# A change to a kernel

A Trainium2 kernel in raw Bass. Each change is traced through the code before it is run; then its result is given, and at the end why.

## The inputs

From the reference program:

~~~python
kernel_name = 'mk_gnn_preln_d4_gnn_r32_a43a1d'
~~~

The reference program's inputs, by name, type and shape:

~~~text
x: float32 [3125, 128]
src: int32 [53125]
dst: int32 [53125]
edge_type_50: int32 [53125]
L0_gnn_W_l: float32 [128, 128]
L0_gnn_b_l: float32 [128]
L0_gnn_W_r: float32 [128, 128]
L0_gnn_gamma: float32 [128]
L0_gnn_beta: float32 [128]
L1_gnn_W1: float32 [4, 128, 128]
L1_gnn_W2: float32 [4, 128, 128]
L1_gnn_Wroot: float32 [4, 128, 128]
L1_gnn_broot: float32 [4, 128]
L1_gnn_Wd: float32 [128, 4]
L2_gnn_Wl1: float32 [128, 128]
L2_gnn_bl1: float32 [128]
L2_gnn_Wr1: float32 [128, 128]
L2_gnn_Wl2: float32 [128, 128]
L2_gnn_bl2: float32 [128]
L2_gnn_Wr2: float32 [128, 128]
L2_gnn_bn_gamma: float32 [128]
L2_gnn_bn_beta: float32 [128]
L2_gnn_bn_mean: float32 [128]
L2_gnn_bn_var: float32 [128]
L3_gnn_bases: float32 [4, 128, 128]
L3_gnn_comps: float32 [50, 4]
L3_gnn_alpha: float32 [50, 1]
~~~

## The kernel

This version passes the check below. Parts that the changes do not touch are left out, as marked.

~~~python
import concourse.bass as bass
from concourse import mybir
from contextlib import ExitStack
F32 = mybir.dt.float32
BF16 = mybir.dt.bfloat16
F16 = mybir.dt.float16
I32 = mybir.dt.int32
ALU = mybir.AluOpType
ACT = mybir.ActivationFunctionType
AX = mybir.AxisListType
N = 3125
D = 128
E = 53125
B = 125
NB = N // B
TC = E // B
ET = 128
TILES = (E + NB * ET) // ET
REC = 6
SC = 17
# ... lines 21 to 23 left out
WC = TC // WCH
NREL = 50
NBAS = 4
BANK = 512
CH = [(c, min(BANK, N - c)) for c in range(0, N, BANK)]
AW = N + 1
XF = NB * D
BN_EPS = 1e-5
GS = 8
MID = 1562
def chainer(eng, s):
    n = [0]
    def link(ins):
        n[0] += 1
        ins.then_inc(s, 1)
        eng.wait_ge(s, n[0])
    return link
def build(nc, x, src, dst, etype, table, wmat, wcol, wrow, out):
    ctx = ExitStack()
    with ctx:
        def sb(name, shape, dt):
            return ctx.enter_context(nc.sbuf_tensor(name, shape, dt))
        def sem(name):
            return ctx.enter_context(nc.semaphore(name))
# ... lines 48 to 55 left out
        A = sb("A", [128, NB * AW], F16)
        R1 = sb("R1", [128, XF], F32)
        R2 = sb("R2", [128, XF], F32)
        P = sb("P", [128, 3 * XF], BF16)
        W = sb("W", [128, 12 * D], F32)
        ident = sb("ident", [128, 128], F32)
        iota = W[:, 0:128]
# ... lines 63 to 68 left out
        small = sb("small", [128, 160], F32)
        atb = sb("atb", [128, 3 * 500 + 126], F16)
        ones16 = sb("ones16", [128, 128], BF16)
        PS = ctx.enter_context(nc.psum_tensor("PS", [128, 8 * BANK], F32))
# ... lines 73 to 78 left out
        def carve(n):
            at[0] += n
            return AF[:, at[0] - n:at[0]]
# ... lines 82 to 103 left out
        with nc.Block() as block:
            @block.sync
            def _(sp):
                for k, a in enumerate((src, dst, etype)):
                    sp.dma_start(e_i[0:B, k * TC:(k + 1) * TC], a.rearrange("(p t) -> p t", t=TC)).then_inc(s_i, 16)
                sp.dma_start(tab[0:B, :], table[0:1, :].broadcast_to((B, NREL * 5))).then_inc(s_tab, 16)
                sp.dma_start(nodes(R1), rows(x)).then_inc(s_x0, 16)
                sp.wait_ge(s_fill, 3)
                sp.dma_start(d_list.rearrange("(p j) r -> p (j r)", p=ET), fills[:, :]).then_inc(s_filled, 16)
                sp.wait_ge(s_filled, 16)
            @block.gpsimd
            def _(pool):
                nc.gpsimd.iota(iota[:, :], [[1, 128]], base=0, channel_multiplier=0,
                               allow_small_or_imprecise_dtypes=True).then_inc(s_iota, 1)
                nc.gpsimd.iota(icol[:, :], [[0, 1]], base=0, channel_multiplier=1,
                               allow_small_or_imprecise_dtypes=True).then_inc(s_iota, 1)
                nc.gpsimd.memset(fills[:, :], 0.0).then_inc(s_fill, 1)
                pool.wait_ge(s_fill, 1)
                nc.gpsimd.memset(fills.rearrange("p (j r) -> p j r", r=REC)[:, :, 1:2], 200.0).then_inc(s_fill, 1)
                nc.gpsimd.memset(ones16[:, :], 1.0).then_inc(s_fill, 1)
            @block.vector
            def _(dve):
# ... lines 126 to 151 left out
                v.tensor_tensor(Hv, hif[f, :].unsqueeze(2).broadcast_to((B, TC, NB)),
                                iota[f, 0:NB].unsqueeze(1).broadcast_to((B, TC, NB)), ALU.is_equal).then_inc(s_H, 1)
# ... lines 154 to 173 left out
                for c in range(STEPS):
# ... lines 175 to 177 left out
                    ins = v.tensor_tensor(r, ps, incl[:, c * SC:(c + 1) * SC, :], ALU.add)
# ... lines 179 to 205 left out
            def _(act):
                TOTv = TOT[0:B, :].rearrange("p (b t) -> p t b", b=NB)
                for c in range(STEPS):
                    act.wait_ge(s_tot, c + 1)
                    ps = PS[0:B, (c % 4) * BANK:(c % 4) * BANK + SC * NB].rearrange("p (t b) -> p t b", b=NB)
                    nc.scalar.copy(TOTv[:, c * SC:(c + 1) * SC, :], ps).then_inc(s_tote, 1)
        s_w, s_ring, s_sa, s_sb2, s_step, s_v2, s_var, s_std, s_h0 = (
            sem(n) for n in ("weights_ready", "ring_ready", "scattered_a", "scattered_b", "scatter_step", "vec2", "var_ready", "std_ready", "h0_out"))
        s_acc = sem("weight_step")
        def layernorm(dve, link, s_var, s_std):
# ... lines 216 to 224 left out
            v.tensor_scalar(var, var, 1.0 / D, 1e-5, ALU.mult, ALU.add).then_inc(s_var, 1)
# ... lines 226 to 242 left out
        with nc.Block() as block:
            @block.vector
            def _(dve):
                v = nc.vector
                recv = rec[0:B, :].rearrange("p (t r) -> p t r", r=REC)
                for c in range(WCH):
                    tc = typf[0:B, c * WC:(c + 1) * WC]
                    with dve.Fori(0, NREL) as r:
                        base = 2 * NREL * c
                        v.tensor_scalar(mask[0:B, 0:WC], tc, iota[0:B, bass.ds(r, 1)], None, ALU.is_equal).then_inc(s_acc, 1)
                        dve.wait_ge(s_acc, r * 2 + (base + 1))
                        for b in range(NBAS):
                            w = recv[:, c * WC:(c + 1) * WC, 2 + b]
                            ins = v.scalar_tensor_tensor(w, mask[0:B, 0:WC], tab[0:B, bass.ds(r * NBAS + b, 1)], w, ALU.mult, ALU.add)
                        ins.then_inc(s_acc, 1)
                        dve.wait_ge(s_acc, r * 2 + (base + 2))
                    dve.sem_inc(s_w, 1)
                link = chainer(dve, s_v2)
# ... lines 261 to 263 left out
                dve.sem_inc(s_w, 1)
            @block.sync
            def _(sp):
                sp.wait_ge(s_w, WCH + 1)
                sp.dma_start(rows(d_h), nodes(R1)).then_inc(s_h0, 16)
                sp.wait_ge(s_h0, 16)
            @block.scalar
            def _(act):
                def fill_ring(i, first, half):
                    lo, hi = (0, SCA) if half == 0 else (SCA, SC)
                    if not first:
                        act.wait_ge((s_sa, s_sb2)[half], i * (16 * (hi - lo)))
                    nc.scalar.copy(posring[0:B, lo:hi], posi[0:B, bass.ds(i * SC + lo, hi - lo)])
                    nc.scalar.copy(recring[0:B, lo * REC:hi * REC],
                                   rec[0:B, bass.ds(i * (SC * REC) + lo * REC, (hi - lo) * REC)]).then_inc(s_ring, 1)
                per = STEPS // WCH
                for c in range(WCH):
# ... lines 281 to 283 left out
                        fill_ring(0, True, 1)
                    with act.Fori(max(c * per, 1), (c + 1) * per) as i:
                        fill_ring(i, False, 0)
                        fill_ring(i, False, 1)
                act_sqrt(act, s_var, s_std)
            @block.gpsimd
            def _(pool):
                with pool.Fori(0, STEPS) as i:
                    for k in range(SC):
                        if k in (0, SCA):
                            pool.wait_ge(s_ring, i * 2 + (1 if k == 0 else 2))
                            pool.sem_inc(s_step, 1)
                        pool.indirect_dma_start(
                            d_list[:, :], bass.IndirectOffsetOnAxis(ap=posring[0:B, k:k + 1], axis=0),
# ... lines 298 to 313 stand in the diff
                sp.dma_start(staged[:, :], d_list.rearrange("(p j) r -> p (j r)", p=ET)).then_inc(s_l, 16)
            @block.gpsimd
            def _(pool):
                nc.gpsimd.iota(inode[:, :], [[1, AW]], base=-MID, channel_multiplier=0,
                               allow_small_or_imprecise_dtypes=True).then_inc(s_cons, 1)
                nc.gpsimd.memset(zero16[:, :], 0.0).then_inc(s_cons, 1)
# ... lines 320 to 370 stand in the diff
            def _(pe):
                def row(b, first, last):
                    for c, w in CH:
                        mm = nc.tensor.matmul(PS[:, c:c + w], ones16[0:B, :], A[0:B, bass.ds(b * AW + c, w)], start=first, stop=last)
                    return mm
                row(0, True, False)
                with pe.Fori(1, NB - 1) as b:
                    row(b, False, False)
                row(NB - 1, False, True).then_inc(s_cd, 1)
            @block.vector
            def _(dve):
# ... lines 382 to 388 stand in the diff
                v.tensor_scalar(pos, cs, 0.0, None, ALU.is_gt).then_inc(s_c4, 1)
                dve.wait_ge(s_a4, 1)
                dve.wait_ge(s_c4, 1)
                link(v.reciprocal(dinv[0:B, :], dinv[0:B, :]))
                link(v.tensor_tensor(dinv[0:B, :], dinv[0:B, :], pos, ALU.mult))
                dve.wait_ge(s_cd, 1)
                for c, w in CH:
                    v.tensor_scalar(R1[0:1, c:c + w], PS[0:1, c:c + w], 1.0, None, ALU.max)
                    ins = v.tensor_scalar(R2[0:1, c:c + w], PS[0:1, c:c + w], 1.0, None, ALU.min)
                link(ins)
                v.reciprocal(R1[0:1, 0:N], R1[0:1, 0:N]).then_inc(s_c4, 1)
            @block.scalar
            def _(act):
                act.wait_ge(s_c4, 1)
                nc.scalar.activation(dinv[0:B, :], small[0:B, 0:NB], ACT.Sqrt).then_inc(s_a4, 1)
            @block.sync
            def _(sp):
                sp.wait_ge(s_c4, 2)
                sp.dma_start(d_invs.rearrange("b p -> p b"), small[0:B, NB:2 * NB],
                             allow_slow_non_contiguous=True).then_inc(s_st4, 16)
                sp.dma_start(d_invd, R1[0:1, 0:N]).then_inc(s_st4, 16)
                sp.dma_start(d_ind, R2[0:1, 0:N]).then_inc(s_st4, 16)
                sp.wait_ge(s_st4, 48)
# ... lines 412 to 414 left out
        def load_and_transpose(tag, h_src, w_src, nw):
            s_hin, s_win, s_t, s_te = (sem(f"{n}_{tag}") for n in ("h_in", "w_in", "hT_psum", "hT_sbuf"))
            with nc.Block() as block:
                @block.sync
                def _(sp):
                    if h_src is not None:
                        sp.dma_start(nodes(R1), rows(h_src)).then_inc(s_hin, 16)
                    if nw:
                        sp.dma_start(W[:, 0:nw], w_src).then_inc(s_win, 16)
                        sp.wait_ge(s_win, 16)
                @block.tensor
                def _(pe):
                    if h_src is not None:
                        pe.wait_ge(s_hin, 16)
                    for g, n in GROUPS:
                        for b in range(g, g + n):
                            t = nc.tensor.transpose(PS[:, g // GB * BANK + (b - g) * B:g // GB * BANK + (b - g + 1) * B],
                                                    nodes(R1)[:, b, :], ident[0:B, 0:B])
                        t.then_inc(s_t, 1)
                @block.scalar
                def _(act):
                    for k, (g, n) in enumerate(GROUPS):
                        act.wait_ge(s_t, k + 1)
                        nc.scalar.copy(R2[:, g * B:(g + n) * B], PS[:, k * BANK:k * BANK + n * B]).then_inc(s_te, 1)
                    act.wait_ge(s_te, len(GROUPS))
        def aggregate(tag):
            s_inv, s_m, s_me = (sem(f"{n}_{tag}") for n in ("inv_in", "sum_psum", "mean_ready"))
            with nc.Block() as block:
                @block.sync
                def _(sp):
                    sp.dma_start(R1[:, 0:N], d_invd.broadcast_to((128, N))).then_inc(s_inv, 16)
                @block.tensor
                def _(pe):
                    def row(b, first, last):
                        for p in range(3):
                            for c, w in CH:
                                mm = nc.tensor.matmul(PS[:, c:c + w], P[0:B, bass.ds(b * D + p * XF, D)],
# ... lines 452 to 459 left out
                def _(dve):
                    dve.wait_ge(s_inv, 16)
                    dve.wait_ge(s_m, 1)
                    for c, w in CH:
                        nc.vector.tensor_tensor(R1[:, c:c + w], PS[:, c:c + w], R1[:, c:c + w], ALU.mult).then_inc(s_me, 1)
                    dve.wait_ge(s_me, len(CH))
# ... lines 466 to 468 left out
        s_c0, s_p0, s_e0, s_v0, s_var0, s_std0, s_hn, s_t0, s_x1i, s_x1, s_x1o, s_ln1, s_lv1, s_ls1 = (
            sem(n) for n in ("cols_in", "lin_psum", "lin_sbuf", "vec5", "bn_var", "bn_std", "bn_done", "y0_psum", "x_again",
                             "x1_ready", "x1_out", "ln1_chain", "ln1_var", "ln1_std"))
        with nc.Block() as block:
            @block.sync
            def _(sp):
                sp.dma_start(cols[:, 0:8], wcol).then_inc(s_c0, 16)
                sp.wait_ge(s_p0, len(CH))
                sp.dma_start(nodes(R1), rows(x)).then_inc(s_x1i, 16)
                sp.wait_ge(s_x1, 1)
                sp.dma_start(rows(d_x), nodes(R1)).then_inc(s_x1o, 16)
            @block.tensor
            def _(pe):
                for c, w in CH:
                    nc.tensor.matmul(PS[:, c:c + w], W[:, 0:D], R1[:, c:c + w], start=True, stop=False)
                    nc.tensor.matmul(PS[:, c:c + w], W[:, D:2 * D], R2[:, c:c + w], start=False, stop=True).then_inc(s_p0, 1)
                pe.wait_ge(s_hn, 1)
                for g, n in GROUPS:
                    for b in range(g, g + n):
                        t = nc.tensor.transpose(PS[0:B, g // GB * BANK + (b - g) * D:g // GB * BANK + (b - g + 1) * D],
                                                PF[:, b * B:(b + 1) * B], ident[:, :])
                    t.then_inc(s_t0, 1)
            @block.scalar
            def _(act):
                act.wait_ge(s_c0, 16)
                for k, (c, w) in enumerate(CH):
                    act.wait_ge(s_p0, k + 1)
                    nc.scalar.activation(PF[:, c:c + w], PS[:, c:c + w], ACT.Identity, bias=cols[:, 0:1]).then_inc(s_e0, 1)
                act.wait_ge(s_var0, 1)
                nc.scalar.activation(cols[:, 9:10], cols[:, 9:10], ACT.Sqrt).then_inc(s_std0, 1)
                act_sqrt(act, s_lv1, s_ls1)
            @block.vector
            def _(dve):
                v = nc.vector
                link = chainer(dve, s_v0)
                dve.wait_ge(s_e0, len(CH))
# ... lines 505 to 510 left out
                v.tensor_scalar(cols[:, 9:10], cols[:, 9:10], 1.0 / N, BN_EPS, ALU.mult, ALU.add).then_inc(s_var0, 1)
# ... lines 512 to 517 left out
                dve.sem_inc(s_hn, 1)
# ... lines 519 to 523 left out
                dve.sem_inc(s_x1, 1)
# ... lines 525 to 535 left out
        s_id16 = sem("ident16_made")
        for q0, groups in SETS:
            s_at, s_ate, s_m2, s_i2, s_m2e, s_atu = (
                sem(f"{n}_{q0}") for n in ("at_psum", "at_sbuf", "sum2_psum", "inv2_in", "mean2", "at_used"))
            Q = len(groups)
            with nc.Block() as block:
                @block.tensor
                def _(pe):
# ... lines 544 to 549 left out
                    def products(db, q, first, last):
                        for k in range(3):
                            mm = nc.tensor.matmul(PS[:, q * BANK:q * BANK + groups[q][1] * B], P[0:B, bass.ds(db * D + k * XF, D)],
# ... lines 553 to 584 left out
                def _(dve):
                    if not q0:
                        nc.vector.tensor_copy(ident16, ident[:, :]).then_inc(s_id16, 1)
                    dve.wait_ge(s_atu, NB * Q)
                    if q0:
                        nc.vector.tensor_copy(PF[:, 0:3 * GB * B], hold).then_inc(s_m2e, 1)
                    for q, (g, n) in enumerate(groups):
                        d = hold[:, q * GB * B:q * GB * B + n * B] if not q0 else PF[:, g * B:(g + n) * B]
                        nc.vector.tensor_copy(d, PS[:, q * BANK:q * BANK + n * B]).then_inc(s_m2e, 1)
                    dve.wait_ge(s_m2e, len(groups) + (1 if q0 else 0))
        s_i2, s_w2, s_m3 = sem("inv_src_in"), sem("weights1_in"), sem("mean2_ready")
        inv2 = atb[:, 0:1600].bitcast(F32)
        with nc.Block() as block:
            @block.sync
            def _(sp):
                sp.dma_start(W[:, :], wmat[:, 2 * D:14 * D]).then_inc(s_w2, 16)
                for k, (c, w) in enumerate(MCH):
                    if k:
                        sp.wait_ge(s_m3, k)
                    sp.dma_start(inv2[:, 0:w], d_invs_row[:, c:c + w].broadcast_to((128, w))).then_inc(s_i2, 16)
                sp.wait_ge(s_w2, 16)
            @block.vector
            def _(dve):
                for k, (c, w) in enumerate(MCH):
                    dve.wait_ge(s_i2, 16 * (k + 1))
                    nc.vector.tensor_tensor(PF[:, c:c + w], PF[:, c:c + w], inv2[:, 0:w], ALU.mult).then_inc(s_m3, 1)
                dve.wait_ge(s_m3, len(MCH))
# ... lines 612 to 617 left out
        s_b1, s_lg, s_cx, s_ce, s_z, s_zr, s_xi, s_zs, s_xo, s_v6, s_zf = (
            sem(n) for n in ("bias1_in", "logits_psum", "logits_ready", "coef_exp", "z_psum", "z_ready", "xb_in", "z_scaled",
                             "xb_out", "vec6", "coef_ready"))
        s_xs, s_xd = sem("xb_sum"), sem("z_add")
        with nc.Block() as block:
            @block.sync
            def _(sp):
                sp.dma_start(brb, wrow[0:1, 0:512].broadcast_to((B, 512))).then_inc(s_b1, 16)
                sp.dma_start(wd[:, :], wmat[:, 20 * D:20 * D + NBAS]).then_inc(s_b1, 16)
                def body(b, first):
                    if not first:
                        sp.wait_ge(s_xs, b)
                        sp.dma_start(rows(d_x)[:, bass.ds(b - 1, 1), :], xb[0:B, 0:D].unsqueeze(1)).then_inc(s_xo, 16)
                        sp.wait_ge(s_xo, b * 16)
                    sp.dma_start(xb[0:B, 0:D].unsqueeze(1), rows(d_x)[:, bass.ds(b, 1), :]).then_inc(s_xi, 16)
# ... lines 633 to 639 left out
            def _(pe):
                pe.wait_ge(s_b1, 32)
                for b in range(NB):
                    mm = nc.tensor.matmul(PS[0:B, 7 * BANK + b * NBAS:7 * BANK + (b + 1) * NBAS], R2[:, b * B:(b + 1) * B], wd[:, :],
                                          start=True, stop=True)
                mm.then_inc(s_lg, 1)
                pe.sem_inc(s_zf, 2)
                for b in range(NB):
                    pe.wait_ge(s_zf, b + 1)
                    for m, t in enumerate((R2, R1, PF)):
                        mm = nc.tensor.matmul(PS[0:B, b % 2 * BANK:(b % 2 + 1) * BANK], t[:, b * B:(b + 1) * B],
                                              W[:, m * 512:(m + 1) * 512], start=m == 0, stop=m == 2)
                    mm.then_inc(s_z, 1)
            @block.vector
            def _(dve):
# ... lines 655 to 662 left out
                v.tensor_tensor(lg, lg, bc, ALU.subtract).then_inc(s_cx, 1)
# ... lines 664 to 667 left out
                dve.sem_inc(s_cx, 1)
                dve.wait_ge(s_b1, 32)
                acc = small[0:B, NB:NB + D]
                def one(b, k):
                    dve.wait_ge(s_z, b + 1)
                    v.tensor_tensor(zb, PS[0:B, k * BANK:(k + 1) * BANK], brb, ALU.add).then_inc(s_zr, 1)
                    dve.wait_ge(s_zs, b + 1)
                    v.tensor_reduce(acc, zb.rearrange("p (k d) -> p d k", k=NBAS), AX.X, ALU.add).then_inc(s_xd, 1)
# ... lines 676 to 683 left out
            def _(act):
# ... lines 685 to 687 left out
                with act.Fori(0, NB) as b:
                    act.wait_ge(s_zr, b + 1)
                    act.sem_inc(s_zf, 1)
                    for k in range(NBAS):
                        ins = nc.scalar.activation(zb[:, k * D:(k + 1) * D], zb[:, k * D:(k + 1) * D], ACT.Relu,
                                                   scale=coef[0:B, bass.ds(b * NBAS + k, 1)])
                    ins.then_inc(s_zs, 1)
        def norm_layer(tag):
            s_x, s_c, s_lv, s_ls = (sem(f"{n}_{tag}") for n in ("x_in", "chain", "ln_var", "ln_std"))
            with nc.Block() as block:
                @block.sync
                def _(sp):
                    sp.dma_start(nodes(R1), rows(d_x)).then_inc(s_x, 16)
                @block.vector
                def _(dve):
                    dve.wait_ge(s_x, 16)
                    link = chainer(dve, s_c)
                    layernorm(dve, link, s_lv, s_ls)
                    split(link)
                @block.scalar
                def _(act):
                    act_sqrt(act, s_lv, s_ls)
# ... lines 710 to 712 left out
        s_c7, s_v7, s_s7, s_p7, s_h2, s_x7, s_n7, s_r7, s_o7 = (
            sem(n) for n in ("l2_in", "vec7", "bn2_std", "y2_psum", "h2_ready", "x2_in", "norm2", "norm_root", "x3_out"))
        with nc.Block() as block:
            @block.sync
            def _(sp):
                sp.dma_start(PF[:, 0:N], d_ind.broadcast_to((128, N))).then_inc(s_c7, 16)
                sp.dma_start(PF[0:B, F0:F0 + D], wrow[0:1, 512:640].broadcast_to((B, D))).then_inc(s_c7, 16)
                sp.wait_ge(s_p7, 1)
                sp.dma_start(nodes(R1), rows(d_x)).then_inc(s_x7, 16)
                sp.wait_ge(s_n7, 2)
                sp.dma_start(rows(d_x), nodes(R1)).then_inc(s_o7, 16)
                sp.wait_ge(s_o7, 16)
            @block.vector
            def _(dve):
# ... lines 727 to 735 left out
                link(v.tensor_scalar(R2[:, 0:N], R2[:, 0:N], sc, sh, ALU.mult, ALU.add))
                dve.wait_ge(s_c7, 32)
                link(v.tensor_scalar(PF[:, 0:N], PF[:, 0:N], sh, None, ALU.mult))
                link(v.scalar_tensor_tensor(R1[:, 0:N], R1[:, 0:N], sc, PF[:, 0:N], ALU.mult, ALU.add))
                dve.sem_inc(s_h2, 1)
# ... lines 741 to 743 left out
                for k, (g, n) in enumerate(GROUPS):
                    link(v.tensor_tensor(y[:, g:g + n, :], PS[0:B, k * BANK:k * BANK + n * D].rearrange("p (b d) -> p b d", b=n),
                                         blb.unsqueeze(1).broadcast_to((B, n, D)), ALU.add))
                link(v.tensor_tensor(nodes(R2), y, y, ALU.mult))
                nrm = small[0:B, 0:NB]
                v.tensor_reduce(nrm, nodes(R2), AX.X, ALU.add).then_inc(s_n7, 1)
# ... lines 750 to 752 left out
                link(v.tensor_tensor(y, y, nrm.unsqueeze(2).broadcast_to((B, NB, D)), ALU.mult))
                dve.wait_ge(s_x7, 16)
                link(v.tensor_tensor(nodes(R1), nodes(R1), y, ALU.add))
                dve.sem_inc(s_n7, 1)
            @block.scalar
            def _(act):
                act.wait_ge(s_h2, 1)
                nc.scalar.activation(cols[:, 10:11], cols[:, 10:11], ACT.Sqrt).then_inc(s_s7, 1)
                act.wait_ge(s_n7, 1)
                nc.scalar.activation(small[0:B, 0:NB], small[0:B, 0:NB], ACT.Sqrt).then_inc(s_r7, 1)
            @block.tensor
            def _(pe):
                pe.wait_ge(s_h2, 2)
                for b in range(NB):
                    o = PS[0:B, b // GB * BANK + b % GB * D:b // GB * BANK + (b % GB + 1) * D]
                    nc.tensor.matmul(o, R1[:, b * B:(b + 1) * B], W[:, 0:D], start=True, stop=False)
                    mm = nc.tensor.matmul(o, R2[:, b * B:(b + 1) * B], W[:, D:2 * D], start=False, stop=True)
                mm.then_inc(s_p7, 1)
        at[0] = 0
        lst = carve(TILES * REC)
        xs = carve(XF)
        G = carve(GS * D)
# ... lines 775 to 780 stand in the diff
        jfirst = carve(TILES)
        tile_f = carve(TILES)
        tile_at = carve(TILES).bitcast(I32)
        jcmp = carve(TILES * NB)
        startf = carve(NB)
        WB = carve(NBAS * D)
        s_l8, s_x8, s_v8, s_lv8, s_ls8, s_h8, s_h8o, s_w8, s_j8 = (
            sem(n) for n in ("list_again", "x3_in", "vec8", "ln3_var", "ln3_std", "h3_ready", "h3_out", "bases_in", "tile_iota"))
        with nc.Block() as block:
            @block.sync
            def _(sp):
                sp.dma_start(nodes(R1), rows(d_x)).then_inc(s_x8, 16)
                sp.dma_start(xs[0:B, :].rearrange("p (b d) -> p b d", b=NB), rows(d_x)).then_inc(s_x8, 16)
                sp.dma_start(lst[:, :], d_list.rearrange("(p j) r -> p (j r)", p=ET)).then_inc(s_l8, 16)
                sp.dma_start(WB[:, :], wmat[:, 16 * D:20 * D]).then_inc(s_w8, 16)
                sp.wait_ge(s_h8, 1)
                sp.dma_start(rows(d_h), nodes(R1)).then_inc(s_h8o, 16)
                sp.wait_ge(s_h8o, 16)
                sp.wait_ge(s_l8, 16)
                sp.wait_ge(s_w8, 16)
            @block.vector
            def _(dve):
                link = chainer(dve, s_v8)
                v = nc.vector
                dve.wait_ge(s_j8, 2)
                z = slice(0, 1)
                cmp3 = jcmp[z, :].rearrange("p (j b) -> p j b", b=NB)
                jb = jrow[z, :].unsqueeze(2).broadcast_to((1, TILES, NB))
                link(v.tensor_copy(startf[z, :], starts[z, 0:NB]))
                sbv = startf[z, :].unsqueeze(1).broadcast_to((1, TILES, NB))
                link(v.tensor_tensor(cmp3, jb, sbv, ALU.is_equal))
                link(v.tensor_reduce(jfirst[z, :], cmp3, AX.X, ALU.add))
                link(v.tensor_tensor(cmp3, jb, sbv, ALU.is_ge))
                link(v.tensor_reduce(tile_f[z, :], cmp3, AX.X, ALU.add))
# ... lines 815 to 818 left out
                link(v.tensor_scalar(jrow[z, :], jrow[z, :], -5.0, None, ALU.add))
                link(v.tensor_tensor(jrow[z, :], jrow[z, :], jfirst[z, :], ALU.mult))
                link(v.tensor_scalar(jrow[z, :], jrow[z, :], 5.0, 32.0, ALU.add, ALU.mult))
                link(v.tensor_tensor(jrow[z, :], jrow[z, :], tile_f[z, :], ALU.add))
                link(v.tensor_copy(tile_at[z, :], jrow[z, :]))
                dve.wait_ge(s_x8, 32)
                layernorm(dve, link, s_lv8, s_ls8)
                link(nc.vector.tensor_tensor(nodes(R1), nodes(R1), dinv[0:B, :].unsqueeze(2).broadcast_to((B, NB, D)), ALU.mult))
                dve.sem_inc(s_h8, 1)
            @block.scalar
            def _(act):
                act_sqrt(act, s_lv8, s_ls8)
            @block.gpsimd
            def _(pool):
                nc.gpsimd.iota(iota, [[1, 128]], base=0, channel_multiplier=0,
# ... lines 834 to 841 stand in the diff
        OS = 4
        with nc.Block() as block:
            @block.gpsimd
            def _(pool):
                with pool.Fori(0, TILES // GS) as i:
                    for k in range(GS):
                        if k % 4 == 0:
                            pool.wait_ge(s_ix[k // 4], i * 16 + 16)
                            pool.sem_inc(s_st8, 1)
                        pool.wait_ge(s_gf, i * GS + (k + 1))
                        pool.sem_inc(s_st8, 1)
                        pool.indirect_dma_start(G[:, k * D:(k + 1) * D], None, d_h[:, :],
                                                bass.IndirectOffsetOnAxis(ap=ixr[:, k:k + 1], axis=0)).then_inc(s_g[k], 16)
            @block.sync
            def _(sp):
                sp.wait_ge(s_idx, 1)
                def body(i, first):
                    for q in range(2):
                        if not first:
                            for k in range(4 * q, 4 * q + 4):
                                sp.wait_ge(s_g[k], i * 16)
                        sp.dma_start(ixr[:, 4 * q:4 * q + 4], idx_i[:, bass.ds(i * GS + 4 * q, 4)]).then_inc(s_ix[q], 16)
                body(0, True)
                with sp.Fori(1, TILES // GS) as i:
                    body(i, False)
                sp.wait_ge(s_ye8, len(GROUPS))
                sp.dma_start(rows(out), xs[0:B, :].rearrange("p (b d) -> p b d", b=NB)).then_inc(s_o8, 16)
                sp.wait_ge(s_o8, 16)
# ... lines 870 to 876 stand in the diff
            @block.vector
            def _(dve):
                v = nc.vector
                v.tensor_copy(idx_i[:, :], lst.rearrange("p (j r) -> p j r", r=REC)[:, :, 0]).then_inc(s_idx, 1)
# ... lines 881 to 887 stand in the diff
                        ins.then_inc(s_oh8, 1)
                for k, (g, n) in enumerate(GROUPS):
                    dve.wait_ge(s_y8, k + 1)
                    for b in range(g, g + n):
                        o = xs[0:B, b * D:(b + 1) * D]
                        ins = v.scalar_tensor_tensor(o, PS[0:B, k * BANK + (b - g) * D:k * BANK + (b - g + 1) * D],
                                                     dinv[0:B, b:b + 1], o, ALU.mult, ALU.add)
                    ins.then_inc(s_ye8, 1)
            @block.tensor
            def _(pe):
                pe.sem_inc(s_gf, GS)
                pe.sem_inc(s_tev, 4)
                with pe.Fori(0, TILES // GS) as i:
                    for k in range(GS):
                        where = pe.value_load(tile_at[0:1, bass.ds(i * GS + k, 1)], min_val=0, max_val=5 * 32 + NB - 1)
# ... lines 903 to 909 stand in the diff
                                         skip_group_check=True).then_inc(s_gf, 1)
                pe.wait_ge(s_tev, NB + 4)
                for k, (g, n) in enumerate(GROUPS):
                    for b in range(g, g + n):
                        for m in range(NBAS):
                            mm = nc.tensor.matmul(PS[0:B, k * BANK + (b - g) * D:k * BANK + (b - g + 1) * D],
                                                  T[:, b * LHW + m * B:b * LHW + (m + 1) * B], WB[:, m * D:(m + 1) * D],
                                                  start=m == 0, stop=m == NBAS - 1)
                    mm.then_inc(s_y8, 1)
def kernel(x, src, dst, edge_type_50, L0_gnn_W_l, L0_gnn_b_l, L0_gnn_W_r, L0_gnn_gamma, L0_gnn_beta, L1_gnn_W1, L1_gnn_W2,
           L1_gnn_Wroot, L1_gnn_broot, L1_gnn_Wd, L2_gnn_Wl1, L2_gnn_bl1, L2_gnn_Wr1, L2_gnn_Wl2, L2_gnn_bl2, L2_gnn_Wr2,
           L2_gnn_bn_gamma, L2_gnn_bn_beta, L2_gnn_bn_mean, L2_gnn_bn_var, L3_gnn_bases, L3_gnn_comps, L3_gnn_alpha):
    import numpy as _np
    import concourse.bacc as _bacc
# ... lines 924 to 939 left out
    o = nc.dram_tensor("out_x", (N, D), F32, kind="ExternalOutput").ap()
# ... lines 941 to 943 left out
~~~

## The check

Each version is built for the chip and then run in the instruction-level simulator with its race detector on. The run must end, and the outputs must be finite and agree with the reference within bounds. A version can fail by a data race, a semaphore race, a deadlock, NaN or inf, wrong values, a read of memory that it has not written, or a refusal by the build. The simulator fills memory that was never written with NaN and refuses most reads of bytes that still belong to an earlier tile.

## Change 1, to the kernel above

~~~diff
--- before.py
+++ after.py
@@ -298,16 +298,25 @@
                             recring[0:B, k * REC:(k + 1) * REC], None).then_inc(s_sa if k < SCA else s_sb2, 16)
                 pool.wait_ge(s_sa, 16 * SCA * STEPS)
                 pool.wait_ge(s_sb2, 16 * (SC - SCA) * STEPS)
+        WIN = 2 * BANK
         OH = R2[:, :].bitcast(F16)
         OHW = XF
         inode = R1[:, 0:AW // 2].bitcast(F16)
         dstl = R1[:, 1600:1600 + TILES]
         lol = R1[:, 2100:2100 + TILES]
+        dloc = R1[:, 2540:2540 + TILES]
+        csum = R1[:, 2990:2990 + 2 * NB]
         loh = atb
-        csum = R1[:, 2600:2600 + NB * len(CH)]
+        atw = atb[:, 0:1600].bitcast(F32)
+        win = atw[:, 300:300 + TILES].bitcast(I32)
+        winb = OH[0:1, 0:TILES]
+        bad = R2[:, 1000:1000 + TILES]
+        scr = R2[:, 1500:1500 + TILES]
+        badsum = R2[:, 2000:2002]
         zero16 = sb("zero16", [128, 2], BF16)
-        s_l, s_cons, s_list, s_oh, s_ohf, s_blk, s_ev, s_acte = (
-            sem(n) for n in ("list_in", "node_iota", "list_split", "onehots_ready", "onehots_free", "block_done", "block_evacuated", "act3"))
+        wide = small[0:1, 158:159].bitcast(I32)
+        s_l, s_cons, s_v3, s_wb, s_wp, s_bs, s_bp = (
+            sem(n) for n in ("list_in", "node_iota", "vec3", "window_row", "window_psum", "outside_sums", "outside_psum"))
         with nc.Block() as block:
             @block.sync
             def _(sp):
@@ -320,51 +329,101 @@
             @block.vector
             def _(dve):
                 v = nc.vector
+                link = chainer(dve, s_v3)
                 dve.wait_ge(s_l, 16)
                 dve.wait_ge(s_cons, 2)
                 sv = staged.rearrange("p (j r) -> p j r", r=REC)
-                v.tensor_scalar(dstl, sv[:, :, 0], -float(MID), None, ALU.add).then_inc(s_list, 1)
-                v.tensor_copy(lol, sv[:, :, 1]).then_inc(s_list, 1)
-                dve.wait_ge(s_list, 2)
-                with dve.Fori(0, TILES // 2) as i:
-                    for k in range(2):
-                        dve.wait_ge(s_ohf, i * 2 + (k + 1))
-                        v.tensor_scalar(OH[:, k * OHW:k * OHW + AW], inode[:, :], dstl[:, bass.ds(i * 2 + k, 1)], None, ALU.is_equal)
-                        v.tensor_scalar(loh[:, k * 128:k * 128 + 128], iota[:, :], lol[:, bass.ds(i * 2 + k, 1)], None,
-                                        ALU.is_equal).then_inc(s_oh, 1)
+                link(v.tensor_copy(win[0:1, :], sv[0:1, :, 0]))
+                link(v.tensor_scalar(win[0:1, :], win[0:1, :], 9, None, ALU.logical_shift_right))
+                link(v.tensor_copy(scr[0:1, :], win[0:1, :]))
+                link(v.tensor_scalar(scr[0:1, :], scr[0:1, :], float(len(CH) - 2), float(BANK), ALU.min, ALU.mult))
+                link(v.tensor_copy(win[0:1, :], scr[0:1, :]))
+                v.tensor_copy(winb.bitcast(BF16), scr[0:1, :]).then_inc(s_wb, 1)
+                link(v.tensor_scalar(dstl, sv[:, :, 0], -float(MID), None, ALU.add))
+                link(v.tensor_copy(lol, sv[:, :, 1]))
+                dve.wait_ge(s_wp, 1)
+                link(v.tensor_tensor(dloc, dstl, PS[:, 0:TILES], ALU.subtract))
+                link(v.tensor_scalar(bad, dloc, float(WIN - MID), None, ALU.is_ge))
+                link(v.scalar_tensor_tensor(bad, dloc, -float(MID), bad, ALU.is_lt, ALU.add))
+                link(v.scalar_tensor_tensor(bad, lol, float(B), bad, ALU.is_lt, ALU.mult))
+                link(v.tensor_reduce(badsum[:, 0:1], bad, AX.X, ALU.add))
+                v.tensor_copy(badsum[:, 1:2].bitcast(BF16)[:, 0:1], badsum[:, 0:1]).then_inc(s_bs, 1)
+                dve.wait_ge(s_bp, 1)
+                link(v.tensor_scalar(scr[0:1, 0:1], PS[0:1, BANK:BANK + 1], 1.0, None, ALU.min))
+                link(v.tensor_copy(wide, scr[0:1, 0:1]))
             @block.tensor
             def _(pe):
-                pe.wait_ge(s_cons, 2)
-                pe.sem_inc(s_ohf, 2)
-                with pe.Fori(0, NB) as b:
-                    first = pe.value_load(starts[0:1, bass.ds(b, 1)], min_val=0, max_val=TILES - 1)
-                    end = pe.value_load(starts[0:1, bass.ds(b + 1, 1)], min_val=1, max_val=TILES)
-                    pe.wait_ge(s_ev, b + 1)
-                    for c, w in CH:
-                        nc.tensor.matmul(PS[:, c:c + 2], ones16[:, :], zero16[:, 0:2], start=True, stop=False,
-                                         skip_group_check=True)
-                    with pe.Fori(first, end) as j:
-                        pe.wait_ge(s_oh, j + 1)
-                        slot = j % 2
+                pe.wait_ge(s_wb, 1)
+                nc.tensor.matmul(PS[:, 0:TILES], ones16[0:1, :], winb.bitcast(BF16), start=True, stop=True).then_inc(s_wp, 1)
+                pe.wait_ge(s_bs, 1)
+                nc.tensor.matmul(PS[0:1, BANK:BANK + 2], badsum[:, 1:2].bitcast(BF16)[:, 0:1], ones16[:, 0:2], start=True,
+                                 stop=True).then_inc(s_bp, 1)
+        EV = 3 * BANK + 24
+        s_oh, s_ohf, s_blk, s_eva, s_evd = (
+            sem(n) for n in ("onehots_ready", "onehots_free", "block_done", "block_left_by_act", "block_left_by_dve"))
+        with nc.Block() as block:
+            @block.vector
+            def _(dve):
+                v = nc.vector
+                def tiles(slots, pitch, width, target):
+                    with dve.Fori(0, NB) as b:
+                        first = dve.value_load(starts[0:1, bass.ds(b, 1)], min_val=0, max_val=TILES - 1)
+                        end = dve.value_load(starts[0:1, bass.ds(b + 1, 1)], min_val=1, max_val=TILES)
+                        with dve.Fori(first, end) as j:
+                            dve.wait_ge(s_ohf, j + (5 - slots))
+                            v.tensor_scalar(OH[:, bass.ds(j % slots * pitch, width)], inode[:, 0:width], target[:, bass.ds(j, 1)],
+                                            None, ALU.is_equal)
+                            v.tensor_scalar(loh[:, bass.ds(j % slots * 128, 128)], iota[:, :], lol[:, bass.ds(j, 1)], None,
+                                            ALU.is_equal).then_inc(s_oh, 1)
+                        dve.wait_ge(s_blk, b + 1)
+                        v.tensor_scalar(A[0:B, bass.ds(b * AW + EV, N - EV)], PS[0:B, EV:N], 0.0, None, ALU.add, ALU.add,
+                                        accum_out=csum[0:B, bass.ds(b * 2 + 1, 1)]).then_inc(s_evd, 1)
+                over = dve.value_load(wide, min_val=0, max_val=1)
+                with dve.If(over == 0):
+                    tiles(4, WIN, WIN, dloc)
+                with dve.Else():
+                    tiles(2, OHW, AW, dstl)
+            @block.tensor
+            def _(pe):
+                pe.sem_inc(s_ohf, 4)
+                def tiles(slots, pitch, banks_of):
+                    with pe.Fori(0, NB) as b:
+                        first = pe.value_load(starts[0:1, bass.ds(b, 1)], min_val=0, max_val=TILES - 1)
+                        end = pe.value_load(starts[0:1, bass.ds(b + 1, 1)], min_val=1, max_val=TILES)
+                        pe.wait_ge(s_eva, b + 1)
+                        pe.wait_ge(s_evd, b + 1)
                         for c, w in CH:
-                            mm = nc.tensor.matmul(PS[:, c:c + w], loh[:, bass.ds(slot * 128, 128)],
-                                                  OH[:, bass.ds(slot * OHW + c, w)], start=False, stop=False,
+                            nc.tensor.matmul(PS[:, c:c + w], ones16[:, :], zero16[:, 0:1].broadcast_to((128, w)), start=True,
+                                             stop=False, skip_group_check=True)
+                        with pe.Fori(first, end) as j:
+                            banks = banks_of(j)
+                            pe.wait_ge(s_oh, j + 1)
+                            for at_, o, w in banks:
+                                mm = nc.tensor.matmul(PS[:, at_ if isinstance(at_, slice) else bass.ds(at_, w)],
+                                                      loh[:, bass.ds(j % slots * 128, 128)],
+                                                      OH[:, bass.ds(j % slots * pitch + o, w)], start=False, stop=False,
+                                                      skip_group_check=True)
+                            mm.then_inc(s_ohf, 1)
+                        for c, w in CH:
+                            mm = nc.tensor.matmul(PS[:, c:c + 2], ones16[:, :], zero16[:, 0:2], start=False, stop=True,
                                                   skip_group_check=True)
-                        mm.then_inc(s_ohf, 1)
-                    for c, w in CH:
-                        mm = nc.tensor.matmul(PS[:, c:c + 2], ones16[:, :], zero16[:, 0:2], start=False, stop=True,
-                                              skip_group_check=True)
-                    mm.then_inc(s_blk, 1)
+                        mm.then_inc(s_blk, 1)
+                def window(j):
+                    at_ = pe.value_load(win[0:1, bass.ds(j, 1)], min_val=0, max_val=BANK * (len(CH) - 2))
+                    return [(at_ + k * BANK, k * BANK, BANK) for k in range(2)]
+                over = pe.value_load(wide, min_val=0, max_val=1)
+                with pe.If(over == 0):
+                    tiles(4, WIN, window)
+                with pe.Else():
+                    tiles(2, OHW, lambda j: [(slice(c, c + w), c, w) for c, w in CH])
             @block.scalar
             def _(act):
-                act.wait_ge(s_list, 2)
-                act.sem_inc(s_ev, 1)
+                act.sem_inc(s_eva, 1)
+                act.sem_inc(s_evd, 1)
                 with act.Fori(0, NB) as b:
                     act.wait_ge(s_blk, b + 1)
-                    for k, (c, w) in enumerate(CH):
-                        ins = nc.scalar.activation(A[0:B, bass.ds(b * AW + c, w)], PS[0:B, c:c + w], ACT.Copy,
-                                                   accum_out=csum[0:B, bass.ds(b * len(CH) + k, 1)])
-                    ins.then_inc(s_ev, 1)
+                    nc.scalar.activation(A[0:B, bass.ds(b * AW, EV)], PS[0:B, 0:EV], ACT.Copy,
+                                         accum_out=csum[0:B, bass.ds(b * 2, 1)]).then_inc(s_eva, 1)
         s_cd, s_v4, s_st4, s_c4, s_a4 = (sem(n) for n in ("deg_psum", "vec4", "degs_out", "deg_ready", "deg_sqrt"))
         with nc.Block() as block:
             @block.tensor
@@ -382,7 +441,7 @@
                 v = nc.vector
                 link = chainer(dve, s_v4)
                 cs = cnt_src[0:B, :]
-                link(v.tensor_reduce(cs, csum[0:B, :].rearrange("p (b k) -> p b k", b=NB), AX.X, ALU.add))
+                link(v.tensor_reduce(cs, csum[0:B, :].rearrange("p (b k) -> p b k", k=2), AX.X, ALU.add))
                 ms, inv, pos = (small[0:B, k * NB:(k + 1) * NB] for k in range(3))
                 link(v.tensor_scalar(ms, cs, 1.0, None, ALU.max))
                 link(v.reciprocal(inv, ms))
@@ -775,6 +834,7 @@
         ixr = carve(GS).bitcast(I32)
         LHW = NBAS * B
         LH = carve(4 * LHW)
+        OHP = carve(4 * B)
         T = carve(NB * LHW)
         idx_i = carve(TILES).bitcast(I32)
         jrow = carve(TILES)
@@ -834,8 +894,8 @@
                                allow_small_or_imprecise_dtypes=True).then_inc(s_j8, 1)
                 nc.gpsimd.iota(jrow[0:1, :], [[1, TILES]], base=0, channel_multiplier=0,
                                allow_small_or_imprecise_dtypes=True).then_inc(s_j8, 1)
-        s_gf, s_oh8, s_tev, s_y8, s_ye8, s_o8, s_st8, s_idx = (
-            sem(n) for n in ("rows_used", "weighted_onehots", "t_sbuf", "y_psum", "y_added",
+        s_lh8, s_gf, s_oh8, s_tev, s_y8, s_ye8, s_o8, s_st8, s_idx = (
+            sem(n) for n in ("onehots_complete", "rows_used", "weighted_onehots", "t_sbuf", "y_psum", "y_added",
                              "out_stored", "gather_step", "indices_int"))
         s_g = [sem(f"gathered_{k}") for k in range(GS)]
         s_ix = [sem(f"index_ring_{q}") for q in range(2)]
@@ -870,7 +930,14 @@
             @block.scalar
             def _(act):
                 with act.Fori(0, NB) as b:
+                    first = act.value_load(starts[0:1, bass.ds(b, 1)], min_val=0, max_val=TILES - 1)
                     end = act.value_load(starts[0:1, bass.ds(b + 1, 1)], min_val=1, max_val=TILES)
+                    with act.Fori(first, end) as j:
+                        act.wait_ge(s_oh8, j + 1)
+                        for k in (2, 3):
+                            ins = nc.scalar.activation(LH[:, bass.ds(j % OS * LHW + k * B, B)], OHP[:, bass.ds(j % OS * B, B)], ACT.Copy,
+                                                       scale=lst[:, bass.ds(j * REC + (2 + k), 1)])
+                        ins.then_inc(s_lh8, 1)
                     act.wait_ge(s_gf, end + GS)
                     nc.scalar.copy(T[:, bass.ds(b * LHW, LHW)], PS[:, bass.ds(b % 4 * BANK, LHW)]).then_inc(s_tev, 1)
                 act.wait_ge(s_tev, NB + 4)
@@ -881,7 +948,9 @@
                 with dve.Fori(0, TILES // OS) as i:
                     for q in range(OS):
                         dve.wait_ge(s_gf, i * OS + (q + GS - OS + 1))
-                        for k in range(NBAS):
+                        v.tensor_scalar(OHP[:, q * B:(q + 1) * B], iota[:, 0:B], lst[:, bass.ds(i * (OS * REC) + (q * REC + 1), 1)], None,
+                                        ALU.is_equal)
+                        for k in range(2):
                             ins = v.tensor_scalar(LH[:, q * LHW + k * B:q * LHW + (k + 1) * B], iota[:, 0:B],
                                                   lst[:, bass.ds(i * (OS * REC) + (q * REC + 1), 1)],
                                                   lst[:, bass.ds(i * (OS * REC) + (q * REC + 2 + k), 1)], ALU.is_equal, ALU.mult)
@@ -903,7 +972,7 @@
                         pe.wait_ge(s_tev, where % 32 + 1)
                         nc.tensor.matmul(PS[:, bass.ds(where // 32 * BANK, 2)], ones16[:, :], zero16[:, 0:2], start=True, stop=True,
                                          skip_group_check=True)
-                        pe.wait_ge(s_oh8, i * GS + (k + 1))
+                        pe.wait_ge(s_lh8, i * GS + (k + 1))
                         pe.wait_ge(s_g[k], i * 16 + 16)
                         nc.tensor.matmul(PS[:, bass.ds(where % 4 * BANK, LHW)], G[:, k * D:(k + 1) * D],
                                          LH[:, k % OS * LHW:(k % OS + 1) * LHW], start=False, stop=True,
~~~

### Trace

1. Hunks in order.
- Names: `WIN`=1024. `dloc`, `csum` in R1. `atw`/`win` in atb. `winb`, `bad`, `scr`, `badsum` in R2. `wide` in small. New semaphores.
- First block: DVE computes a window base per tile; PE broadcasts it in bank 0 and sums misfits in bank 1.
- Second block: DVE makes one-hots in 4 or 2 slots, PE accumulates two banks or seven, and ACT and DVE both empty PSUM (`s_eva`, `s_evd`).
- `csum` is reduced with k=2.
- `OHP` is carved. The L3 one-hots are split between DVE (k=0,1) and ACT (k=2,3), with `s_lh8`.

2. Sizes. TILES = 56325//128 = 440, AW = 3126, XF = 3200. R1: inode 0:1563, dstl 1600:2040, lol 2100:2540, dloc 2540:2980, csum 2990:3040; all disjoint. In atb's f16 columns, loh slots take 0:512 and win 600:1480. R2: winb 0:220, bad 1000:1440, scr 1500:1940, badsum 2000:2002. The OH slots overwrite these only in the next Block, when they are dead. Where `staged` lives is left out.

3. Window base. `win` takes field 0 of partition 0, shifts right by 9; `scr` = min(.,5)*512, at most 2560, exact in bf16. Every dependent step is linked. `winb` carries `s_wb`; the K=1 matmul with `ones16[0:1, :]` copies the base to 128 partitions and signals `s_wp`. The later overwrite of `scr[0:1, 0:1]` follows `s_bp`, hence also the `winb` read.

4. Arithmetic. dloc = dst-1562-base and inode[c] = c-1562, so they match at c = dst-base. Misfits are dloc >= 1024-1562 or dloc < -1562, masked by lol < 125, so padding rows (lol 200) never count. The bf16 copy keeps a positive count nonzero, and only the written bf16 half of `badsum[:, 1:2]` is read. `wide` becomes 0 or 1. Any misfit simply chooses the fallback. The DVE waits on `s_l` and `s_cons` 2 cover staged, inode and zero16.

5. Slot reuse. `s_ohf` starts at 4. With four slots, tile j waits for j+1: consumed >= j-3, so tile j-4 is done. With two slots it waits for j+3: consumed >= j-1, so tile j-2 is done. At j=0 both pass; at j=439 they ask for 440 and 442, against 4+436 and 4+438. PE matmuls complete in program order, so the increment on the last bank's matmul covers the tile.

6. PSUM content. Every chunk gets a full-width zero with `start=True`, so untouched banks read 0. At base 2560 the window covers 2560:3584, within 4096. In bank 6 only 53 columns were zeroed, but the start clears the bank's bits, so columns beyond are overwritten and then accumulated; nobody reads past N. The fallback writes the exact CH widths. The zero operand is a step-0 read of a memset column.

7. Block handshake. ACT seeds `s_eva` and `s_evd`; PE at b waits b+1 on both. DVE's first `s_evd` increment follows `s_blk` >= 1, which follows PE seeing ACT's seed, so the two incrementers are ordered. DVE makes all tiles of b, then waits `s_blk` b+1; PE needs only those tiles and the evacuation of b-1. For b=24 no cycle appears either.

8. Does the split share a bank? EV = 1560, while bank 3 is 1536:2048. ACT reads 0:1560 and DVE reads 1560:3125 after the same `s_blk`, so both can read bank 3, partitions 0:125, together. The Trainium skill's PSUM page states that a ScalarE read beside a VectorE read on one bank and quadrant collides on the chip. No line orders them. The columns are disjoint and neither access writes PSUM; PE's next write waits for both. The race detector objects to this only if it models read-against-read bank conflicts, not just conflicting bytes. This stays as the main risk.

9. Evacuated data. A receives 1560 + 1565 columns per block, in place of seven pieces; csum gets 2b from ACT and 2b+1 from DVE, each element written once. The accumulators are fp32, and the next block sums k=2 over 50 columns.

10. Does ACT's `s_lh8` reach 440? ACT now runs only from starts[b] to starts[b+1], while PE waits for all 440 tiles. In the old kernel DVE waited for `s_ohf` up to 440 with 2 seeded, so PE had to consume at least 438 tiles in [starts[0], starts[25]). With fewer the passing version would hang. A table ending at 438 or 439 would satisfy that bound too, but `max_val=TILES` and the reliance on full consumption point to a last entry of 440. The line that computes it is left out.

11. L3 slots. DVE waits `s_gf` >= j+5 with 8 seeded: consumed >= j-3, so slot j%4 is free. PE consumes after `s_lh8`, which follows ACT's OHP reads, so OHP reuse is ordered too. PE's single wait also covers k=0,1 through ACT's `s_oh8` wait. ACT finishes block b's one-hots, then waits `s_gf` end+8, which needs only those tiles; the next block's one-hots come after T is copied. PE can start the next block's first tile meanwhile, since `s_tev` has 4 seeded. No cycle.

12. Space and operands. The carve total is 2640+3200+1024+8+2000+500+12500+440+440+1320+11000+25+512 = 35609 fp32, below A's 39075. ACT Copy with a per-partition scale fits the ScalarE form func(scale*in+bias). GpSimd touches no PSUM, and each DVE operation has at most one PSUM input.

13. Weighing. Values, slots and semaphores close. The riskiest new access is the joint read of bank 3 at EV; the bytes are disjoint and both reads finish before PE rewrites, through `pe.wait_ge(s_eva, b + 1)` and `pe.wait_ge(s_evd, b + 1)`. On silicon this would collide. In the described check it would be a bank conflict only if reads count against reads. A pass is the likelier forecast, with a data race the main alternative.

Verdict before the run: it passes the check (chance of passing: 62 in 100).

### Result

The version failed with a data race.

~~~text
PsumBankConflict: PSUM bank conflict (core 0): DVE READ(PS) and the earlier Activation READ(PS) both use PSUM bank 3, partitions 0-31, and nothing orders them: the earlier instruction is Activation instruction #127 and engine DVE is only synchronized with Activation instructions through #126.
Prior Instruction I-1658 : ACT Activation out=[dt.float16@A_set:R[Activation_tmp_1648][[78150, 125], [1, 1560]], dt.float32@R1_set:R[Activation_tmp_1656][[3200, 125], [1, 1]]] in=[dt.float32@PS_set:[[4096, 125], [1, 1560]], 0, 1, 0] func=ActivationFunctionType.Copy  update:S[block_left_by_act]++1
Current Instruction I-1386 : DVE TensorScalarPtr out=[dt.float16@A_set:R[DVE_tmp_1376][[78150, 125], [1, 1565]], dt.float32@R1_set:R[DVE_tmp_1384][[3200, 125], [1, 1]]] in=[dt.float32@PS_set+1560:[[4096, 125], [1, 1565]], 0] op0=AluOpType.add reverse0=False op1=AluOpType.add reverse1=False apply_transpose=False is_tensor_scalar_addr=False is_scalar_tensor_tensor=False is_tensor_tensor_scan=False negate_second_output=False  update:S[block_left_by_dve]++1
~~~

## Trying a fix

Step 8 found it: the message's bank 3 conflict is the ACT read of 1560 columns from column 0 beside the DVE read of 1565 from `PS_set+1560`. Both are released by `s_blk`. A repair must put `EV` on a bank boundary, which keeps both engines evacuating.

~~~diff
--- before.py
+++ after.py
@@ -359,5 +359,5 @@
                 nc.tensor.matmul(PS[0:1, BANK:BANK + 2], badsum[:, 1:2].bitcast(BF16)[:, 0:1], ones16[:, 0:2], start=True,
                                  stop=True).then_inc(s_bp, 1)
-        EV = 3 * BANK + 24
+        EV = 3 * BANK
         s_oh, s_ohf, s_blk, s_eva, s_evd = (
             sem(n) for n in ("onehots_ready", "onehots_free", "block_done", "block_left_by_act", "block_left_by_dve"))
~~~

With `EV` at 1536, ACT reads banks 0 to 2 and DVE reads banks 3 to 6, 1589 columns. Both parts still join at `b * AW + EV`, so `A` and the two `csum` columns cover all 3125 nodes, and PE still waits for both engines. No space total or semaphore count moves. What remains is a fault later in the run that the conflict hid, such as in the ACT half of the L3 one-hots; that weighs moderately. Chance of passing: 82 in 100.

The patched version passed the check.

The run confirms that a split on a bank edge clears the conflict and that the rest of the change passes this check; it was not run on a chip. The patch cures the fault: after `EV` = 1536 no bank is read by both engines. It adds no wait and gives up no overlap; 24 columns per block move from ScalarE to VectorE. The boundary was not the only possible repair, as "must" suggested: a semaphore that orders the two reads would also remove this conflict, at the price of their overlap.

## Why change 1 failed

The deciding rule is the message's: unordered accesses by two engines to one bank on the same partitions conflict, though both are reads of disjoint columns. The Trainium skill's PSUM page agrees. Before the change, ScalarE alone emptied these banks in this Block.

A chip could be harmed (not run): that page reports `PSUM_COLLISION` on every measured execute where such reads overlap in time, mostly with wrong data read. Here ScalarE reaches bank 3 only in its last 24 columns, while VectorE reads its 488 columns of that bank first. Whether they meet there depends on timing that no line fixes.

The trace in hindsight. Step 8 found the exact fault: `EV` lies in bank 3, both engines read it after the same `s_blk`, and "No line orders them." It then left open, without support, that the detector might object only to conflicting bytes.

Step 13 turned that doubt into a pass. The two waits it quotes, `pe.wait_ge(s_eva, b + 1)` and `pe.wait_ge(s_evd, b + 1)`, order TensorE's next write after both reads; they do not order ScalarE against VectorE. Disjoint columns are no defence either, since the PSUM page that step 8 cites takes bank × quadrant as the unit, reads against reads included. Its "On silicon this would collide" is also too strong: the code allows the collision but does not force it. The check's list names a data race and no bank conflict; the result shows that a PSUM bank conflict counts as a data race.

The printed lines settled it: 1560 is not a multiple of 512, and the two reads of a block have only the same `s_blk` count in front of them. The other counts recheck: slot waits of 440 and 442 at the last tile, and 35609 carved elements against 39075. The patched version changed none of these and passed, so the check found no second fault behind the first.

To carry over. When a change splits the columns of an fp32 PSUM evacuation on the same partitions between ScalarE and VectorE, divide the split column by 512: unless it falls on a bank edge, or a semaphore orders the two reads, they can collide in the shared bank even at disjoint columns.
